# A change to a kernel

A Trainium2 kernel in raw Bass. Each change is traced through the code before it is run; then its result is given, and at the end why.

## The inputs

From the reference program:

~~~python
kernel_name = 'mk_adj_preln_d2_adj_r2_1492f6'
_drawn_inputs = setup_inputs
def setup_inputs(seed: int=0):
    np.random.seed(seed)
    _w = jnp.asarray
    def _rec_inputs():
        import jax
        import jax.numpy as jnp
        _gk = jax.random.key(seed)
        x = -0.0005207 + 1.001 * jax.random.normal(jax.random.fold_in(_gk, 1), (8192, 128), jnp.float32)
        _a = jax.random.bernoulli(jax.random.fold_in(_gk, 2), 0.000244141, (8192, 8192))
        _a = jnp.logical_or(_a, jnp.swapaxes(_a, -1, -2))
        _a = jnp.logical_or(_a, jnp.eye(8192, dtype=bool))
        _af = _a.astype(jnp.float32)
        adj = _af
        return (x, adj)
    x, adj = _rec_inputs()
    def _L0_gnn_setup():
        import jax, jax.numpy as jnp
        import numpy as np
        NEG_INF = -9000000000000000.0
        ALPHA = 0.2
        key = jax.random.key(seed)
        ks = jax.random.split(key, 8)
        N, F = (4096, 128)
        h = jax.random.normal(ks[0], (N, F), dtype=jnp.float32)
        adj = jax.random.randint(ks[1], (N, N), 0, 2).astype(jnp.float32)
        W = jax.random.normal(ks[2], (F, F), dtype=jnp.float32) * 0.05
        a = jax.random.normal(ks[3], (2 * F, 1), dtype=jnp.float32) * 0.05
        w_ih = jax.random.normal(ks[4], (3 * F, F), dtype=jnp.float32) * 0.05
        w_hh = jax.random.normal(ks[5], (3 * F, F), dtype=jnp.float32) * 0.05
        b_ih = jax.random.normal(ks[6], (3 * F,), dtype=jnp.float32) * 0.05
        b_hh = jax.random.normal(ks[7], (3 * F,), dtype=jnp.float32) * 0.05
        return {'h': h, 'adj': adj, 'W': W, 'a': a, 'w_ih': w_ih, 'w_hh': w_hh, 'b_ih': b_ih, 'b_hh': b_hh}
    _L0_gnn_all = _L0_gnn_setup()
    _L0_gnn_in = {k: v for k, v in _L0_gnn_all.items() if k in ('W', 'a', 'w_ih', 'w_hh', 'b_ih', 'b_hh')}
    del _L0_gnn_all
    def _L1_gnn_setup():
        import jax, jax.numpy as jnp
        import numpy as np
        N_NODES = 8192
        D_FEAT = 128
        key = jax.random.key(seed)
        k1, k2, k3 = jax.random.split(key, 3)
        x = jax.random.normal(k1, (N_NODES, D_FEAT), dtype=jnp.float32)
        adj_matrix = jax.random.uniform(k2, (N_NODES, N_NODES), dtype=jnp.float32) / N_NODES
        W = jax.random.normal(k3, (D_FEAT, D_FEAT), dtype=jnp.float32) / np.sqrt(D_FEAT)
        b = jnp.zeros((D_FEAT,), dtype=jnp.float32)
        return {'x': x, 'adj_matrix': adj_matrix, 'W': W, 'b': b}
    _L1_gnn_all = _L1_gnn_setup()
    _L1_gnn_in = {k: v for k, v in _L1_gnn_all.items() if k in ('W', 'b')}
    del _L1_gnn_all
    return {'x': x, 'adj': adj, 'L0_gnn_W': _L0_gnn_in['W'], 'L0_gnn_a': _L0_gnn_in['a'], 'L0_gnn_w_ih': _L0_gnn_in['w_ih'], 'L0_gnn_w_hh': _L0_gnn_in['w_hh'], 'L0_gnn_b_ih': _L0_gnn_in['b_ih'], 'L0_gnn_b_hh': _L0_gnn_in['b_hh'], 'L1_gnn_W': _L1_gnn_in['W'], 'L1_gnn_b': _L1_gnn_in['b']}
def setup_inputs(seed=0):
    import zlib
    import numpy as np
    out = dict(_drawn_inputs(seed))
    spreads = {'L1_gnn_b': (0.0, 0.1)}
    factors = {'L0_gnn_a': 8.0, 'L0_gnn_b_hh': 4.693}
    for name, (base, spread) in spreads.items():
        noise = np.random.default_rng([zlib.crc32(name.encode()), seed]).standard_normal(out[name].shape)
        drawn = base * np.exp(spread * noise) if base else spread * noise
        out[name] = jnp.asarray(drawn.astype(out[name].dtype))
    for name, factor in factors.items():
        out[name] = (out[name] * factor).astype(out[name].dtype)
    return out
~~~

## The kernel

This version passes the check below. Parts that the changes do not touch are left out, as marked.

~~~python
from contextlib import ExitStack
import concourse.bass as bass
from concourse import mybir
N = 8192
F = 128
P = 128
NT = N // P
CH = 2048
NC = N // CH
GC = 512
NG = N // GC
GPC = CH // GC
# ... lines 13 to 16 left out
SLOPE = 0.2
# ... lines 18 to 20 left out
NS = NT // 2
HALF = N // 2
PLANES = 16
GROUPS = N // PLANES
# ... lines 25 to 30 left out
ROWW = F + 3
# ... lines 32 to 35 left out
FINE = 3072.0
# ... lines 37 to 49 left out
AX = mybir.AxisListType
def graph_layers(nc, xb, adj, w, wt, a, w_ih, w_hh, wiht, whht, b_ih, b_hh, w1, w1t, b1, out):
    outer = ExitStack()
    with outer:
# ... lines 54 to 57 left out
        edge_lists(nc, sem, q_out, redo, xb, adj, w, wt, a, wiht, whht, b_ih, b_hh, w1t, b1, out)
# ... lines 59 to 66 left out
def edge_lists(nc, sem, q_out, redo, xb, adj, w, wt, a, wiht, whht, b_ih, b_hh, w1t, b1, out):
    ctx = ExitStack()
    with ctx:
# ... lines 70 to 73 left out
        X = [sb(f"X{b}", [P, HALF]) for b in range(4)]
        H = sb("H", [P, NT, F])
        WG = sb("WG", [P, NT, ROWW])
        ATF = sb("ATF", [P, 4 * CAP])
        JK = sb("JK", [P, 1024])
# ... lines 79 to 93 left out
        onesb = sb("onesb", [P, P], bf16)
        ident = sb("ident", [P, P])
        identh = sb("identh", [P, P], f16)
        lessb = sb("lessb", [P, P], bf16)
        ones = sb("ones", [P, P])
        wext = sb("wext", [P, F + 2])
        BB = sb("BB", [P, 4 * F])
        DW = sb("DW", [P, PLANES, P], bf16)
        GROW = sb("GROW", [P, GROUPS], bf16)
# ... lines 103 to 139 left out
        SHL = sb("SHL", [P, NT, 2])
        WS = sb("WS", [P, NT])
# ... lines 142 to 146 left out
        kt = sb("kt", [P, 4])
        odd = sb("odd", [P, 4])
        bad = sb("bad", [P, 10])
# ... lines 150 to 153 left out
        hTq = [ATF[:, 512 * b:512 * (b + 1)] for b in range(4)]
# ... lines 155 to 172 left out
        z0, z1 = JK[:, 740:740 + NT], JK[:, 804:804 + NT]
        dmb = JK[:, 870:870 + P]
# ... lines 175 to 180 left out
        ht_d = nc.dram_tensor("h_columns", [P, N], f32).ap()
# ... lines 182 to 189 left out
        V = bank[0:2]
# ... lines 191 to 198 left out
        GP = ps("GP", 1024)
        GQ = ps("GQ")
        TGh = TG[:, 0:256].bitcast(f16).rearrange("p (k f) -> p k f", f=256)
        GP3 = GP[:, :].rearrange("p (t f) -> p t f", f=512)
# ... lines 203 to 208 left out
        p_tr, p_ht, p_wh, p_ev = sem("p_tr"), sem("p_ht"), sem("p_wh"), sem("p_ev")
        p_hout, p_htout, p_tab = sem("p_hout"), [sem(f"p_hto{b}") for b in range(4)], sem("p_tab")
        p_dm, p_dmt, p_k, p_self, p_exp, p_gw, p_bb, p_flag = (
            sem(n) for n in ("p_dm", "p_dmt", "p_k", "p_self", "p_exp", "p_gw", "p_bb", "p_flag"))
# ... lines 213 to 229 left out
            if value > 0:
                eng.wait_ge(s, value)
# ... lines 232 to 240 stand in the diff
                for q in range(8):
                    sp.dma_start(H[:, q * 8:(q + 1) * 8, :], xb[:, q * 8:(q + 1) * 8, :]).then_inc(p_x[q], 16)
                def x_load(h):
                    t = h // 2
                    if h >= 4:
                        n = place(h - 4)
                        if n is None:
                            sp.wait_ge(c_half, h - 3)
                            sp.wait_ge(g_dx, (h - 4) // 2 + 1)
# ... lines 250 to 261 stand in the diff
                bias_row(BH, b_hh[0:2 * F])
                sp.wait_ge(p_con, 1)
# ... lines 264 to 270 stand in the diff
                    if k > 0:
                        sp.wait_ge(p_ev, k)
                        sp.wait_ge(p_one, 2)
                        sp.dma_start(tab_t[:, 4 * k - 4:4 * k, :], WG[:, 4 * k - 4:4 * k, :]).then_inc(p_tab, 16)
                sp.wait_ge(p_ev, 16)
                sp.dma_start(tab_t[:, 60:64, :], WG[:, 60:64, :]).then_inc(p_tab, 16)
                sp.wait_ge(p_hout, 128)
                for b in range(4):
                    sp.wait_ge(p_htout[b], 64)
                def rows_load(q):
                    u = q % 2
                    wait(sp, d_upd, 4 * (q - 1))
                    wait(sp, g_hl, q - 1)
                    if q == 0:
                        sp.wait_ge(p_gw, 3)
                        sp.wait_ge(p_wa, 1)
                    sp.dma_start(XT[u].rearrange("p (t f) -> p t f", f=F), xb[:, 2 * q:2 * q + 2, :]).then_inc(r_in[u], 16)
                    sp.dma_start(HS[u].rearrange("p (t f) -> p t f", f=F), h_d[:, 2 * q:2 * q + 2, :]).then_inc(r_in[u], 16)
                    sp.dma_start(HT[u], ht_d[:, q * 256:(q + 1) * 256]).then_inc(r_in[u], 16)
                def g_store(q):
                    sp.wait_ge(a_g, q + 1)
# ... lines 292 to 306 stand in the diff
                        sp.wait_ge(c_half, 2 * NT)
                        sp.wait_ge(g_dx, NT)
# ... lines 309 to 313 left out
                    sp.dma_start(X[k % 4][:, :], adj[t * P:(t + 1) * P, (k % 2) * HALF:(k % 2 + 1) * HALF]).then_inc(
# ... lines 315 to 325 left out
            def _(pool):
                nc.gpsimd.memset(B1[:, :], 0.0).then_inc(p_con, 1)
                nc.gpsimd.memset(ident[:, :], 0.0).then_inc(p_id, 1)
                nc.gpsimd.memset(ones[:, :], 1.0)
                nc.gpsimd.memset(epst, EPS)
                nc.gpsimd.memset(half, -0.5)
                nc.gpsimd.memset(onesb[:, :], 1.0).then_inc(p_one, 1)
                pool.wait_ge(p_id, 1)
                nc.gpsimd.affine_select(out=ident[:, :], in_=ident[:, :], compare_op=ALU.not_equal, fill=1.0,
                                        base=0, pattern=[[-1, P]], channel_multiplier=1).then_inc(p_id, 1)
                nc.gpsimd.memset(WG[:, :, F + 2:F + 3], 1.0).then_inc(p_one, 1)
# ... lines 337 to 347 left out
                nc.gpsimd.memset(GROW[:, :], 0.0).then_inc(p_con, 1)
                deviation(2)
                for b in range(PLANES):
                    nc.gpsimd.tensor_scalar(DW[:, b, :], ident[:, :], 2.0 ** (LOWBITS + b), None, ALU.mult).then_inc(p_con, 1)
                    if b == 8:
                        deviation(3)
                nc.gpsimd.tensor_scalar(lessb[:, :], ident[:, :], -1.0, None, ALU.mult).then_inc(p_con, 1)
# ... lines 355 to 361 left out
                nc.gpsimd.affine_select(out=TRI[:, :], in_=ones[:, :], compare_op=ALU.is_gt, fill=0.0, base=0,
                                        pattern=[[1, P]], channel_multiplier=-1).then_inc(p_con, 1)
                nc.gpsimd.affine_select(out=BID[:, :], in_=ident[:, :], compare_op=ALU.not_equal, fill=-1.0, base=1,
                                        pattern=[[-1, P]], channel_multiplier=1).then_inc(p_con, 1)
                nc.gpsimd.tensor_copy(identh[:, :], ident[:, :]).then_inc(p_con, 1)
# ... lines 367 to 373 left out
                nc.gpsimd.tensor_tensor(GW[:, 1, :, :], wrawv, GW[:, 0, :, :], ALU.subtract).then_inc(p_gw, 1)
# ... lines 375 to 387 left out
                                g_e[q % 3], 16)
                def deviation_2(q):
# ... lines 390 to 396 stand in the diff
                        pool.wait_ge(x_in[h % 4], (h // 4 + 1) * 16)
                        block = X[h % 4][:, at:at + P]
# ... lines 399 to 405 left out
                    nc.gpsimd.tensor_tensor(DX[q % 2][:, u, :], block, DW[:, t // 4, :], ALU.mult).then_inc(g_dx, 1)
                def hidden_low(q):
                    pool.wait_ge(a_hh, q + 1)
                    nc.gpsimd.tensor_tensor(HH[:, 1, :], HT[q % 2], HH[:, 0, :], ALU.subtract).then_inc(g_hl, 1)
# ... lines 410 to 419 stand in the diff
                        gather(n - 1)
                for u in range(2):
# ... lines 422 to 432 left out
            def _(act):
# ... lines 434 to 440 left out
                act.dma_start(w1T[:, :], w1t).then_inc(wt_in, 16)
                def column(k):
# ... lines 443 to 448 stand in the diff
                        WG[:, k * 4:k * 4 + 4, 0:F + 2].rearrange("p (b t) f -> p b t f", t=2),
                        A3[k % 2][:, :, 0:2 * (F + 2)].rearrange("p b (t f) -> p b t f", f=F + 2),
                        ACT.Copy).then_inc(p_ev, 1)
                for q in range(8):
# ... lines 453 to 458 left out
                    if q > 0:
                        features(2 * q - 1)
# ... lines 461 to 468 stand in the diff
                        return
                    act.wait_ge(x_in[h % 4], (h // 4 + 1) * 16)
                    if n == 0:
                        act.wait_ge(p_hout, 128)
                    wait(act, a_nz, n)
                    nc.scalar.activation(J8, Xu[h % 4], ACT.Sign, accum_out=NZ[:, h:h + 1]).then_inc(a_nz, 1)
                def offsets(q):
                    act.wait_ge(o_pe, q + 1)
                    wait(act, m_pe, q - 1)
                    if q < 2:
                        act.wait_ge(p_con, CONSTS)
                        act.wait_ge(p_self, 7)
                    nc.scalar.activation(M[q % 2][:, :, SLOTS:SLOTS + 1].rearrange("p u c -> p (u c)"), OFFP, ACT.Copy)
                    nc.scalar.activation(M[q % 2][:, :, SLOTS + 2:SLOTS + 4], SHL[:, 2 * q:2 * q + 2, :], ACT.Copy).then_inc(
# ... lines 483 to 489 left out
                def edge_weights(q):
                    act.wait_ge(d_att, 3 * q + 3)
                    wait(act, d_oh, q - 1)
                    nc.scalar.activation(WE[q % 2][:, :], DF[:, :], ACT.Exp).then_inc(a_w, 1)
                def hidden_high(q):
                    act.wait_ge(r_in[q % 2], (q // 2 + 1) * 48)
                    wait(act, g_pe, q)
                    nc.scalar.activation(HH[:, 0, :], HT[q % 2], ACT.Copy).then_inc(a_hh, 1)
                def gate_bias(q):
                    wait(act, d_tmp, 2 * q)
                    if q == 0:
                        act.wait_ge(p_flag, 2)
                        act.wait_ge(p_bb, 2)
                    nc.scalar.activation(GP3[:, :, :], BB[:, :].rearrange("p (o f) -> p o f", o=1).to_broadcast(
                        [P, 2, 4 * F]), ACT.Copy).then_inc(a_bias, 1)
                def attended_high(q):
                    act.wait_ge(d_nrm, 2 * q + 1)
                    wait(act, t_pe, q)
                    for u in range(2):
                        ins = nc.scalar.activation(hpp[:, 0, u * F:(u + 1) * F], AG3[:, u, 0:F], ACT.Copy,
                                                   scale=rden[:, 2 * q + u:2 * q + u + 1])
                    ins.then_inc(a_hi, 1)
                def attended_columns(q):
                    act.wait_ge(t_pe, q + 1)
                    wait(act, g_pe, q)
                    nc.scalar.activation(hpT[:, :, :], TGh, ACT.Copy).then_inc(a_hp, 1)
                def gate_values(q):
                    act.wait_ge(g_pe, q + 1)
                    wait(act, d_upd, 4 * q)
                    nc.scalar.activation(rz[:, :, :], GP3[:, :, F:3 * F], ACT.Tanh, scale=0.5 / WSCALE).then_inc(a_rz, 1)
                def candidate(q):
                    act.wait_ge(d_tmp, 2 * q + 2)
                    nc.scalar.activation(nn[:, :, :], tmp[:, :, :], ACT.Tanh, scale=1.0 / WSCALE).then_inc(a_nn, 1)
                def normed_columns(q):
                    act.wait_ge(n_pe, q + 1)
                    wait(act, j_pe, q)
                    nc.scalar.activation(h2T[:, :], GQ[:, 256:512], ACT.Relu).then_inc(a_h2, 1)
                def rows_out(q):
                    act.wait_ge(j_pe, q + 1)
                    wait(act, g_out[q % 2], 16 * (q // 2))
# ... lines 530 to 564 stand in the diff
                    nc.scalar.activation(J8, Xu[k % 4], ACT.Sign, accum_out=NZ[:, h:h + 1]).then_inc(a_nz, 1)
            @block.vector
            def _(dve):
# ... lines 568 to 580 left out
                def normalised(q):
# ... lines 582 to 585 left out
                    for t in range(q * 8, q * 8 + BY_DVE):
                        ins = nc.vector.tensor_scalar(H[:, t, :], H[:, t, :], mvx[:, t, 0:1], rsx[:, t:t + 1], ALU.subtract,
# ... lines 588 to 592 left out
                for q in range(8):
# ... lines 594 to 596 left out
                    if q == 0:
                        dve.wait_ge(p_wa, 1)
                        nc.vector.tensor_copy(wext[:, 0:2], GP[:, 0:2]).then_inc(p_ab, 1)
                    if q == 3:
                        dve.wait_ge(p_con, 3)
                        nc.vector.memset(GROW[0:1, :], -TOP).then_inc(p_con, 1)
                        nc.vector.memset(GROW[32:33, 256:512], 256.0).then_inc(p_con, 1)
                        for k in range(2):
                            nc.vector.tensor_copy(GROW[64:65, 256 * k:256 * k + 256], IOT[64:65, 0:256]).then_inc(p_con, 1)
# ... lines 606 to 628 left out
                def decode(q):
# ... lines 630 to 635 left out
                    nc.vector.tensor_scalar(GI[:, :, :], KI[:, :, :], GROUPS - 1, None, ALU.bitwise_and).then_inc(d_dec, 1)
                    nc.vector.tensor_scalar(TI[:, :, :], KI[:, :, :], LOWBITS, None, ALU.arith_shift_right).then_inc(d_dec, 1)
                    dve.wait_ge(d_dec, at + 2)
                    nc.vector.tensor_scalar(GG[:, :, :], GI[:, :, :], 1.0 - 127.0 * GROUPS, None, ALU.add).then_inc(d_dec, 1)
                    dve.wait_ge(d_dec, at + 3)
                    nc.vector.tensor_scalar(r0, TI[:, :, :], TOP / GROUPS, None, ALU.add).then_inc(d_dec, 1)
# ... lines 642 to 645 left out
                    nc.vector.tensor_tensor(r1, r0, PW[:, :, :], ALU.subtract).then_inc(d_dec, 1)
# ... lines 647 to 669 left out
                    nc.vector.tensor_reduce(DEG[:, 2 * q:2 * q + 2], VL[:, :, :], AX.X, ALU.add).then_inc(d_dec, 1)
                def compare(q):
                    dve.wait_ge(a_off, q + 1)
                    wait(dve, e_pe, q - 1)
                    if q == 0:
                        dve.wait_ge(p_con, CONSTS)
                        for b in range(4):
                            dve.wait_ge(p_htout[b], 64)
# ... lines 678 to 683 left out
                def select(q):
# ... lines 685 to 689 left out
                    nc.vector.tensor_tensor(KK[:, :], POSC[:, :], col(SLOTS), ALU.subtract).then_inc(d_sel, 1)
# ... lines 691 to 697 left out
                    nc.vector.tensor_reduce(J1[:, :], PR[:, :, :], AX.X, ALU.add).then_inc(d_sel, 1)
# ... lines 699 to 703 left out
                    nc.vector.tensor_reduce(SS[q % 2][:, :], EX[:, :, SLOTS + 2:SLOTS + 4], AX.X, ALU.add).then_inc(d_sel, 1)
                    dve.wait_ge(d_sel, at + 8)
                    nc.vector.tensor_scalar(ZM[:, :], SS[q % 2][:, :], kt[:, 2:3], None, ALU.add).then_inc(d_sel, 1)
                    dve.wait_ge(d_sel, at + 9)
                    nc.vector.scalar_tensor_tensor(LRM[q % 2][:, :], ZM[:, :], SLOPE, ZM[:, :], ALU.mult, ALU.max).then_inc(
                        d_sel, 1)
                def scores(q):
                    dve.wait_ge(g_e[q % 3], (q // 3 + 1) * 160)
                    wait(dve, a_w, q)
                    dve.wait_ge(d_sel, 10 * q + 10)
                    nc.vector.tensor_tensor(ZE[:, :], SS[q % 2][:, :],
                                            GB[q % 3][:, :, 1:2].rearrange("p e c -> p (e c)"), ALU.add).then_inc(d_att, 1)
                    dve.wait_ge(d_att, 3 * q + 1)
                    nc.vector.scalar_tensor_tensor(ZE[:, :], ZE[:, :], SLOPE, ZE[:, :], ALU.mult, ALU.max).then_inc(d_att, 1)
                    dve.wait_ge(d_att, 3 * q + 2)
                    nc.vector.tensor_tensor(DF[:, :], ZE[:, :], LRM[q % 2][:, :], ALU.subtract).then_inc(d_att, 1)
                def onehot(q):
                    wait(dve, ag_pe, q - 1)
                    if q == 0:
                        dve.wait_ge(p_exp, 1)
# ... lines 724 to 735 left out
                def attended_scale(q):
                    dve.wait_ge(ag_pe, q + 1)
                    nc.vector.reciprocal(rden[:, 2 * q:2 * q + 2], AG3[:, :, F:F + 1].rearrange("p u f -> p (u f)")).then_inc(
                        d_nrm, 1)
                def attended_low(q):
                    dve.wait_ge(a_hi, q + 1)
                    for u in range(2):
                        ins = nc.vector.scalar_tensor_tensor(hpp[:, 1, u * F:(u + 1) * F], AG3[:, u, 0:F],
                                                             rden[:, 2 * q + u:2 * q + u + 1],
                                                             hpp[:, 0, u * F:(u + 1) * F], ALU.mult, ALU.subtract)
                    ins.then_inc(d_nrm, 1)
                def gate_sum(q):
                    dve.wait_ge(a_rz, q + 1)
                    wait(dve, a_nn, q)
                    nc.vector.scalar_tensor_tensor(tmp[:, :, :], rz[:, :, 0:F], 1.0, GP3[:, :, 3 * F:4 * F], ALU.add,
                                                   ALU.mult).then_inc(d_tmp, 1)
                    dve.wait_ge(d_tmp, 2 * q + 1)
                    nc.vector.scalar_tensor_tensor(tmp[:, :, :], tmp[:, :, :], 0.5, GP3[:, :, 0:F], ALU.mult,
                                                   ALU.add).then_inc(d_tmp, 1)
                def update(q):
# ... lines 756 to 761 left out
                    nc.vector.scalar_tensor_tensor(x1v, HS[u].rearrange("p (t f) -> p t f", f=F), 0.0, nn[:, :, :],
                                                   ALU.max, ALU.subtract).then_inc(d_upd, 1)
# ... lines 764 to 780 left out
                def normed(q):
                    dve.wait_ge(g_rs, q + 1)
                    wait(dve, n_pe, q)
                    for t in range(2):
                        ins = nc.vector.tensor_scalar(h2n[:, t * F:(t + 1) * F], X1[q % 2][:, t * F:(t + 1) * F],
                                                      mv[:, t, 0:1], rstd[:, t:t + 1], ALU.subtract, ALU.mult)
                    ins.then_inc(d_h2, 1)
                def own_rows(q):
                    dve.wait_ge(a_g, q + 1)
                    dve.wait_ge(ag_pe, q + 1)
                    for u in range(2):
                        t = 2 * q + u
# ... lines 793 to 820 stand in the diff
                    if 0 <= n - 1 < NS:
# ... lines 822 to 853 stand in the diff
                    wait(dve, l_pe, t - 3)
                    for e in range(KT5):
# ... lines 856 to 864 left out
                def late_ones(k):
# ... lines 866 to 868 left out
                    nc.vector.tensor_scalar(Y[0][:, :], X[k % 4][:, :], 1.0, 0.0, ALU.is_equal, ALU.add, saturate=False,
                                            accum_out=ON[:, k:k + 1]).then_inc(d_on, 1)
                def examine():
                    nc.vector.tensor_reduce(bad[:, 2:3], rden[:, :], AX.X, ALU.max).then_inc(k_v, 1)
                    nc.vector.tensor_tensor(bad[:, 5:6], kt[:, 2:3], bad[:, 5:6], ALU.subtract).then_inc(k_v, 1)
                    nc.vector.tensor_reduce(bad[:, 0:1], END[:, :], AX.X, ALU.max).then_inc(k_v, 1)
# ... lines 875 to 878 left out
                    nc.vector.tensor_reduce(bad[:, 1:2], JK[:, 0:6 * F], AX.X, ALU.max).then_inc(k_v, 1)
                def tally():
                    dve.wait_ge(a_nz, 2 * NT)
                    nc.vector.tensor_reduce(odd[:, 0:1], NZ[:, :], AX.X, ALU.add).then_inc(k_v, 1)
                    nc.vector.tensor_reduce(odd[:, 1:2], DEG[:, :], AX.X, ALU.add).then_inc(k_v, 1)
                    nc.vector.tensor_reduce(odd[:, 2:3], DG[:, :], AX.X, ALU.add).then_inc(k_v, 1)
                    if unseen:
# ... lines 886 to 888 left out
                        nc.vector.tensor_tensor(ON3, NZ3, ON3, ALU.subtract).then_inc(k_v, 1)
# ... lines 890 to 892 left out
                    nc.vector.tensor_tensor(odd[:, 0:1], odd[:, 0:1], odd[:, 1:2], ALU.subtract).then_inc(k_v, 1)
                    dve.wait_ge(k_v, 11)
                    nc.vector.tensor_tensor(odd[:, 0:1], odd[:, 0:1], odd[:, 2:3], ALU.subtract).then_inc(k_v, 1)
                    nc.vector.tensor_reduce(odd[:, 1:2], ON[:, :], AX.X, ALU.add).then_inc(k_v, 1)
                def judge():
                    dve.wait_ge(k_pe, 1)
                    nc.vector.tensor_reduce(bad[:, 3:4], GP[:, 0:1], AX.X, ALU.max).then_inc(k_v, 1)
                    nc.vector.tensor_reduce(bad[:, 4:5], GP[:, P:2 * P], AX.X, ALU.max).then_inc(k_v, 1)
                    nc.vector.tensor_reduce(bad[:, 6:7], GP[:, 1:2], AX.X, ALU.max).then_inc(k_v, 1)
                    dve.wait_ge(k_v, 16)
                    nc.vector.tensor_scalar(bad[:, 7:8], bad[:, 0:1], float(CAP), None, ALU.is_le).then_inc(k_v, 1)
                    limits = ((1, WMOST), (2, 2.0 ** 24), (3, 0.5), (4, WNORM), (5, SPREAD), (6, 0.5))
                    for n, (at, limit) in enumerate(limits):
                        dve.wait_ge(k_v, 17 + n)
                        nc.vector.scalar_tensor_tensor(bad[:, 7:8], bad[:, at:at + 1], limit, bad[:, 7:8], ALU.is_le,
                                                       ALU.mult).then_inc(k_v, 1)
                    dve.wait_ge(k_v, 23)
                    nc.vector.tensor_scalar(bad[:, 8:9], bad[:, 7:8], 0.5, None, ALU.is_lt).then_inc(k_v, 1)
# ... lines 911 to 928 left out
            def _(pe):
                pe.wait_ge(w_in, 64)
                nc.tensor.matmul(GP[:, 0:2], wtt, acol, start=True, stop=True).then_inc(p_wa, 1)
                def weighted(k):
                    pe.wait_ge(p_ht, k + 1)
                    wait(pe, p_ev, k - 1)
                    for b in range(2):
                        for d in range(2):
                            at = d * (F + 2)
                            i = (b * 2 + d) * F
                            ins = nc.tensor.matmul(bank[(2 * k + b) % 4][:, at:at + F + 2], hTq[k % 4][:, i:i + F],
# ... lines 940 to 943 left out
                for k in range(16):
# ... lines 945 to 947 left out
                    wait(pe, p_ht, k - 1)
                    for t in range(4):
                        ins = nc.tensor.transpose(TP[k % 2][:, t * F:(t + 1) * F], H[:, k * 4 + t, :], ident[:, :])
                    ins.then_inc(p_tr, 1)
# ... lines 952 to 965 stand in the diff
                    if d == 0:
                        wait(pe, d_top, 4 * (t - 2) + 1)
                    if n is None:
                        pe.wait_ge(x_in[h % 4], (h // 4 + 1) * 16)
                    else:
# ... lines 971 to 977 stand in the diff
                        pe.wait_ge(g_dx, t + 1)
                        at = t % 4 * P
                        nc.tensor.matmul(V[u][:, at:at + P], lessb[:, :], DX[t // 2 % 2][:, u, :], start=False, stop=False,
                                         skip_group_check=True)
                        nc.tensor.matmul(V[u], onesb[:, :], GROW[:, :], start=False, stop=True,
                                         skip_group_check=True).then_inc(c_v, 1)
                def prefix(q):
                    pe.wait_ge(d_dec, 18 * q + 18)
                    wait(pe, d_sel, 10 * (q - 1) + 8)
                    for u in range(2):
                        nc.tensor.matmul(DGP[:, u:u + 1], DX[q % 2][:, u, :], onesb[:, 0:1], start=True, stop=True)
                    nc.tensor.matmul(OFFP, TRI[:, :], DEG[:, 2 * q:2 * q + 2], start=True, stop=True).then_inc(o_pe, 1)
                def differences(q):
                    pe.wait_ge(a_dg, q + 1)
                    nc.tensor.matmul(DMP, BID[:, :], M[q % 2][:, :, :].rearrange("p u c -> p (u c)"), start=True,
                                     stop=True).then_inc(m_pe, 1)
                def expand(q):
                    pe.wait_ge(a_dm, q + 1)
                    pe.wait_ge(d_cmp, q + 1)
                    for u in range(2):
                        for e in range(KT5):
                            ins = nc.tensor.matmul(EX[:, KT5 * u + e, :], AT[q % 2][:, u, e * P:(e + 1) * P],
                                                   DMS[q % 2][:, u, :], start=True, stop=True)
                    ins.then_inc(e_pe, 1)
                def aggregate(q):
                    pe.wait_ge(d_oh, q + 1)
                    wait(pe, d_nrm, 2 * q)
                    for u in range(2):
                        nc.tensor.matmul(AG3[:, u, :], SD[q % 2][:, u, :], WG[:, 2 * q + u, 2:F + 3], start=True, stop=False)
                        for e in range(KT5 * u, KT5 * (u + 1)):
                            ins = nc.tensor.matmul(AG3[:, u, :], SW[q % 2][:, e, :], GB[q % 3][:, e, 2:F + 3], start=False,
                                                   stop=(e == KT5 * (u + 1) - 1))
                    ins.then_inc(ag_pe, 1)
                def attended(q):
                    pe.wait_ge(d_nrm, 2 * q + 2)
                    wait(pe, a_hp, q)
                    for part in range(2):
                        for t in range(2):
                            ins = nc.tensor.transpose(TGh[:, part, t * F:(t + 1) * F], hpp[:, part, t * F:(t + 1) * F],
                                                      identh[:, :])
                    ins.then_inc(t_pe, 1)
                def gates(q):
# ... lines 1020 to 1022 left out
                    for t in range(2):
                        at = GP[:, t * 512:(t + 1) * 512]
# ... lines 1025 to 1033 left out
                def normed(q):
                    pe.wait_ge(d_h2, q + 1)
                    wait(pe, a_g, q)
                    for t in range(2):
                        ins = nc.tensor.transpose(GQ[:, 256 + t * F:256 + (t + 1) * F], h2n[:, t * F:(t + 1) * F],
                                                  ident[:, :])
                    ins.then_inc(n_pe, 1)
                def projected(q):
                    pe.wait_ge(a_h2, q + 1)
                    wait(pe, a_g, q)
                    for t in range(2):
                        at = GQ[:, t * F:(t + 1) * F]
                        nc.tensor.matmul(at, ones[:, :], B1[:, :], start=(t == 0), stop=False, skip_group_check=True)
                        ins = nc.tensor.matmul(at, h2T[:, t * F:(t + 1) * F], w1T[:, :], start=False, stop=(t == 1),
                                               skip_group_check=True)
                    ins.then_inc(j_pe, 1)
# ... lines 1050 to 1077 stand in the diff
                    wait(pe, d_out, t - 3)
                    for e in range(KT5):
                        ins = nc.tensor.matmul(bank[t % 4][:, 0:F], SU[t % 4][:, e, :], GR[t % 6][:, e, :], start=(e == 0),
# ... lines 1081 to 1083 left out
                nc.tensor.matmul(GP[:, 0:2], ones[:, :], odd[:, 0:2], start=True, stop=True)
                nc.tensor.matmul(GP[:, P:2 * P], ones[:, :], tmp[:, 0, :], start=True, stop=True).then_inc(k_pe, 1)
                pe.wait_ge(k_v, 24)
                nc.tensor.matmul(TG[0:1, 0:1], bad[:, 8:9], ones[:, 0:1], start=True, stop=True).then_inc(k_all, 1)
def any_adjacency(nc, outer, xb, adj, w, a, w_ih, w_hh, b_ih, b_hh, w1, b1, out):
    x_t = xb.rearrange("p t f -> t p f")
    out_t = out.rearrange("p t f -> t p f")
    adj_t = adj.rearrange("(t p) n -> t p n", p=P)
    ctx = ExitStack()
    with ctx:
# ... lines 1094 to 1104 left out
        ident = sb("ident", [P, P])
        ones = sb("ones", [1, P])
# ... lines 1107 to 1135 left out
        scol = sb("scol", [P, 1])
# ... lines 1137 to 1147 left out
        GP = ps("GP")
# ... lines 1149 to 1152 left out
        with nc.Block() as block:
# ... lines 1154 to 1168 left out
            def _(pool):
                nc.gpsimd.memset(ident[:, :], 0.0).then_inc(s_id, 1)
                nc.gpsimd.memset(ones[:, :], 1.0).then_inc(s_id, 1)
# ... lines 1172 to 1194 left out
            def _(dve):
# ... lines 1196 to 1207 left out
                nc.vector.tensor_copy(bias[:, :], GP[:, :]).then_inc(s_v, 1)
# ... lines 1209 to 1305 left out
        with nc.Block() as block:
# ... lines 1307 to 1327 left out
            def _(dve):
# ... lines 1329 to 1342 left out
                def maximum(e, u):
                    wait(dve, a_v, (e + 1) * NC)
                    nc.vector.tensor_reduce(mx[:, :], mx4[:, :], AX.X, ALU.max).then_inc(a_max, 1)
# ... lines 1346 to 1351 left out
                def leaky(e, u, c):
                    dve.wait_ge(a_x, e * NC + c + 1)
                    z = Z[u][:, c * CH:(c + 1) * CH]
                    nc.vector.scalar_tensor_tensor(z, z, SLOPE, z, ALU.mult, ALU.max).then_inc(a_l, 1)
# ... lines 1356 to 1454 left out
            def _(act):
                def add(e, u, c):
                    act.wait_ge(a_v, e * NC + c + 1)
                    z = Z[u][:, c * CH:(c + 1) * CH]
                    nc.scalar.activation(z, z, ACT.Identity, bias=scol[:, :]).then_inc(a_x, 1)
                def add_max(e):
                    act.wait_ge(a_max, e * KM + 1)
                    nc.scalar.activation(mxs[:, :], mx[:, :], ACT.Identity, bias=scol[:, :]).then_inc(a_ms, 1)
                def exp(e, u, c):
# ... lines 1464 to 1467 left out
                    nc.scalar.activation(z, z, ACT.Exp, bias=nm[:, :], accum_out=rs[u][:, c:c + 1]).then_inc(a_p, 1)
# ... lines 1469 to 1511 left out
            def _(pe):
# ... lines 1513 to 1530 left out
                def gru(g, part):
                    if part == 0:
                        pe.wait_ge(g_v, g * KV + 3)
                        nc.tensor.transpose(TG[:, 0:F], hp[:, :], ident[:, :])
                        nc.tensor.transpose(TG[:, F:2 * F], hs[:, :], ident[:, :]).then_inc(g_p, 1)
# ... lines 1536 to 1541 left out
                    elif part == 2:
                        pe.wait_ge(g_v, g * KV + 12)
                        nc.tensor.transpose(TG[:, 0:F], hp[:, :], ident[:, :]).then_inc(g_p, 1)
                    else:
                        pe.wait_ge(g_a, g * KA + 4)
                        nc.tensor.matmul(GP[:, 0:F], gT[:, 0:F], w1T[:, :], start=True, stop=True).then_inc(g_p, 1)
# ... lines 1548 to 1659 left out
~~~

## The check

Each version is built for the chip and then run in the instruction-level simulator with its race detector on. The run must end, and the outputs must be finite and agree with the reference within bounds. A version can fail by a data race, a semaphore race, a deadlock, NaN or inf, wrong values, a read of memory that it has not written, or a refusal by the build. The simulator fills memory that was never written with NaN and refuses most reads of bytes that still belong to an earlier tile.

## Change 1, to the kernel above

~~~diff
--- before.py
+++ after.py
@@ -232,9 +232,11 @@
         late = [t for t in range(NT) if LATE and t % LATE == LATE - 1]
         seen = [h for h in range(2 * NT) if h // 2 not in late]
         unseen = [h for h in range(2 * NT) if h // 2 in late]
-        SLOTS_N = NS + 6
+        SLOTS_N = NS + 4
         def place(h):
             return seen.index(h) if h in seen else None
+        def side(h):
+            return h % 2 ^ h // NT
         with nc.Block() as block:
             @block.sync
             def _(sp):
@@ -250,12 +252,11 @@
                         else:
                             sp.wait_ge(d_y, n + 1)
                             sp.wait_ge(a_nz, n + 1)
-                    sp.dma_start(X[h % 4][:, :], adj[t * P:(t + 1) * P, (h % 2) * HALF:(h % 2 + 1) * HALF]).then_inc(
+                    sp.dma_start(X[h % 4][:, :], adj[t * P:(t + 1) * P, side(h) * HALF:(side(h) + 1) * HALF]).then_inc(
                         x_in[h % 4], 16)
                 def bias_row(dst, src):
                     sp.dma_start(dst, src.rearrange("(o n) -> o n", o=1).to_broadcast([P, src.shape[0]])).then_inc(b_in, 16)
-                for h in range(4):
-                    x_load(h)
+                x_load(0)
                 bias_row(BB[:, 0:F], b_ih[2 * F:3 * F])
                 bias_row(BB[:, F:3 * F], b_ih[0:2 * F])
                 bias_row(BB[:, 3 * F:4 * F], b_hh[2 * F:3 * F])
@@ -264,7 +265,8 @@
                 sp.dma_start(B1[0:1, :], b1.rearrange("(o n) -> o n", o=1)).then_inc(b_in, 16)
                 for k in range(16):
                     sp.wait_ge(p_ht, k + 1)
-                    sp.dma_start(ht_d[:, k * 512:(k + 1) * 512], hTq[k % 4][:, :]).then_inc(p_htout[k % 4], 16)
+                    if k in (5, 9, 13):
+                        x_load(k // 4)
                     if k % 2:
                         q = k // 2
                         sp.dma_start(h_d[:, q * 8:(q + 1) * 8, :], H[:, q * 8:(q + 1) * 8, :]).then_inc(p_hout, 16)
@@ -292,15 +294,16 @@
                     sp.dma_start(g_t[:, 2 * q:2 * q + 2, :], GT[q % 2][:, :].rearrange("p (t f) -> p t f", f=F)).then_inc(
                         g_out[q % 2], 16)
                 for n in range(SLOTS_N):
-                    for h in (4 * n + 4, 4 * n + 5, 4 * n + 6):
+                    if 0 <= n - 4 < NS:
+                        g_store(n - 4)
+                    for h in (4 * n + 4, 4 * n + 5):
                         if h < 2 * NT:
                             x_load(h)
-                    if 0 <= n - 2 < NS:
-                        rows_load(n - 2)
-                    if 4 * n + 7 < 2 * NT:
-                        x_load(4 * n + 7)
-                    if 0 <= n - 5 < NS:
-                        g_store(n - 5)
+                    if 0 <= n - 1 < NS:
+                        rows_load(n - 1)
+                    for h in (4 * n + 6, 4 * n + 7):
+                        if h < 2 * NT:
+                            x_load(h)
                 def late_load(k):
                     t = unseen[k] // 2
                     if k < 4:
@@ -390,7 +393,7 @@
                     pool.wait_ge(d_st, 4 * q + 4)
                     nc.gpsimd.tensor_tensor(rstd, ve, half, ALU.pow).then_inc(g_rs, 1)
                 def own_columns(t):
-                    q, u, h = t // 2, t % 2, 2 * t + t // 32
+                    q, u, h = t // 2, t % 2, 2 * t
                     at = t * P % HALF
                     n = place(h)
                     if n is None:
@@ -410,10 +413,10 @@
                 for n in range(SLOTS_N):
                     if n < NS:
                         own_columns(2 * n)
+                    if 0 <= n - 2 < NS:
+                        hidden_low(n - 2)
                     if 0 <= n - 3 < NS:
-                        hidden_low(n - 3)
-                    if 0 <= n - 4 < NS:
-                        deviation_2(n - 4)
+                        deviation_2(n - 3)
                     if n < NS:
                         own_columns(2 * n + 1)
                     if 0 <= n - 1 < NS:
@@ -443,6 +446,8 @@
                     act.wait_ge(p_tr, k + 1)
                     wait(act, p_htout[k % 4], k // 4 * 16)
                     nc.scalar.activation(hTq[k % 4][:, :], TP[k % 2][:, :], ACT.Relu).then_inc(p_ht, 1)
+                    act.wait_ge(p_ht, k + 1)
+                    act.dma_start(ht_d[:, k * 512:(k + 1) * 512], hTq[k % 4][:, :]).then_inc(p_htout[k % 4], 16)
                 def features(k):
                     act.wait_ge(p_wh, k + 1)
                     nc.scalar.activation(
@@ -461,8 +466,6 @@
                     column(2 * q + 1)
                     features(2 * q)
                 features(15)
-                act.wait_ge(p_self, 6)
-                nc.scalar.activation(WS[:, :], z0, ACT.Exp).then_inc(p_exp, 1)
                 def nonzeros(h):
                     n = place(h)
                     if n is None:
@@ -530,35 +533,37 @@
                     wait(act, d_xg, q - 1)
                     nc.scalar.activation(GT[q % 2][:, :], GQ[:, 0:256], ACT.Copy).then_inc(a_g, 1)
                 for n in range(SLOTS_N):
+                    if 0 <= n - 3 < NS:
+                        gate_values(n - 3)
                     if n < NS:
                         nonzeros(4 * n)
-                    if 0 <= n - 4 < NS:
-                        candidate(n - 4)
+                        nonzeros(4 * n + 1)
+                    if n == 1:
+                        act.wait_ge(p_self, 6)
+                        nc.scalar.activation(WS[:, :], z0, ACT.Exp).then_inc(p_exp, 1)
                     if 0 <= n - 1 < NS:
                         offsets(n - 1)
                     if 0 <= n - 3 < NS:
-                        hidden_high(n - 3)
-                        attended_high(n - 3)
-                    if n < NS:
-                        nonzeros(4 * n + 1)
-                    if 0 <= n - 3 < NS:
-                        gate_bias(n - 3)
+                        candidate(n - 3)
+                    if 0 <= n - 2 < NS:
+                        edge_weights(n - 2)
                     if 0 <= n - 1 < NS:
                         row_steps(n - 1)
-                    if 0 <= n - 3 < NS:
-                        attended_columns(n - 3)
-                    if 0 <= n - 5 < NS:
-                        normed_columns(n - 5)
+                    if 0 <= n - 2 < NS:
+                        hidden_high(n - 2)
+                        gate_bias(n - 2)
                     if n < NS:
                         nonzeros(4 * n + 2)
+                    if 0 <= n - 3 < NS:
+                        normed_columns(n - 3)
                     if 0 <= n - 2 < NS:
-                        edge_weights(n - 2)
-                    if 0 <= n - 3 < NS:
-                        gate_values(n - 3)
-                    if 0 <= n - 5 < NS:
-                        rows_out(n - 5)
+                        attended_high(n - 2)
                     if n < NS:
                         nonzeros(4 * n + 3)
+                    if 0 <= n - 3 < NS:
+                        rows_out(n - 3)
+                    if 0 <= n - 2 < NS:
+                        attended_columns(n - 2)
                 for k, h in enumerate(unseen):
                     act.wait_ge(x_in[k % 4], (NT // 2 + k // 4 + 1) * 16)
                     act.wait_ge(a_nz, len(seen) + k)
@@ -793,28 +798,29 @@
                         ins = nc.vector.scalar_tensor_tensor(XG[:, t, :], GT[q % 2][:, u * F:(u + 1) * F], DG[:, t:t + 1],
                                                              X1[q % 2][:, u * F:(u + 1) * F], ALU.mult, ALU.add)
                     ins.then_inc(d_xg, 1)
-                dve.wait_ge(p_ev, 16)
-                scol = WG[:, :, 0:1].rearrange("p t f -> p (t f)")
-                dcol = WG[:, :, 1:2].rearrange("p t f -> p (t f)")
-                nc.vector.tensor_reduce(bad[:, 6:7], dcol, AX.X, ALU.max).then_inc(p_dm, 1)
-                dve.wait_ge(p_dm, 1)
-                nc.vector.tensor_scalar(dmb, ones[:, :], bad[:, 6:7], None, ALU.mult).then_inc(p_dm, 1)
-                nc.vector.tensor_reduce(bad[:, 5:6], dcol, AX.X, ALU.min)
-                nc.vector.tensor_tensor(z0, scol, dcol, ALU.add).then_inc(p_self, 1)
-                nc.vector.tensor_scalar(SHL[:, :, 0:1].rearrange("p t c -> p (t c)"), scol, FINE, FINE, ALU.add,
-                                        ALU.subtract).then_inc(p_self, 1)
-                dve.wait_ge(p_self, 2)
-                nc.vector.scalar_tensor_tensor(z0, z0, SLOPE, z0, ALU.mult, ALU.max).then_inc(p_self, 1)
-                dve.wait_ge(p_dmt, 1)
-                nc.vector.tensor_reduce(kt[:, 2:3], GP[:, 0:P], AX.X, ALU.max).then_inc(p_k, 1)
-                dve.wait_ge(p_k, 1)
-                nc.vector.tensor_scalar(z1, scol, kt[:, 2:3], None, ALU.add).then_inc(p_self, 1)
-                dve.wait_ge(p_self, 4)
-                nc.vector.scalar_tensor_tensor(z1, z1, SLOPE, z1, ALU.mult, ALU.max).then_inc(p_self, 1)
-                dve.wait_ge(p_self, 5)
-                nc.vector.tensor_tensor(z0, z0, z1, ALU.subtract).then_inc(p_self, 1)
-                nc.vector.tensor_tensor(SHL[:, :, 1:2].rearrange("p t c -> p (t c)"), scol,
-                                        SHL[:, :, 0:1].rearrange("p t c -> p (t c)"), ALU.subtract).then_inc(p_self, 1)
+                def self_terms():
+                    dve.wait_ge(p_ev, 16)
+                    scol = WG[:, :, 0:1].rearrange("p t f -> p (t f)")
+                    dcol = WG[:, :, 1:2].rearrange("p t f -> p (t f)")
+                    nc.vector.tensor_reduce(bad[:, 6:7], dcol, AX.X, ALU.max).then_inc(p_dm, 1)
+                    dve.wait_ge(p_dm, 1)
+                    nc.vector.tensor_scalar(dmb, ones[:, :], bad[:, 6:7], None, ALU.mult).then_inc(p_dm, 1)
+                    nc.vector.tensor_reduce(bad[:, 5:6], dcol, AX.X, ALU.min)
+                    nc.vector.tensor_tensor(z0, scol, dcol, ALU.add).then_inc(p_self, 1)
+                    nc.vector.tensor_scalar(SHL[:, :, 0:1].rearrange("p t c -> p (t c)"), scol, FINE, FINE, ALU.add,
+                                            ALU.subtract).then_inc(p_self, 1)
+                    dve.wait_ge(p_self, 2)
+                    nc.vector.scalar_tensor_tensor(z0, z0, SLOPE, z0, ALU.mult, ALU.max).then_inc(p_self, 1)
+                    dve.wait_ge(p_dmt, 1)
+                    nc.vector.tensor_reduce(kt[:, 2:3], GP[:, 0:P], AX.X, ALU.max).then_inc(p_k, 1)
+                    dve.wait_ge(p_k, 1)
+                    nc.vector.tensor_scalar(z1, scol, kt[:, 2:3], None, ALU.add).then_inc(p_self, 1)
+                    dve.wait_ge(p_self, 4)
+                    nc.vector.scalar_tensor_tensor(z1, z1, SLOPE, z1, ALU.mult, ALU.max).then_inc(p_self, 1)
+                    dve.wait_ge(p_self, 5)
+                    nc.vector.tensor_tensor(z0, z0, z1, ALU.subtract).then_inc(p_self, 1)
+                    nc.vector.tensor_tensor(SHL[:, :, 1:2].rearrange("p t c -> p (t c)"), scol,
+                                            SHL[:, :, 0:1].rearrange("p t c -> p (t c)"), ALU.subtract).then_inc(p_self, 1)
                 for n in range(SLOTS_N):
                     if n < NS:
                         ones_of(4 * n)
@@ -822,32 +828,34 @@
                         top(2 * n - 2)
                         top(2 * n - 1)
                         decode(n - 1)
+                    if n == 1:
+                        self_terms()
+                    if 0 <= n - 3 < NS:
+                        gate_sum(n - 3)
                     if n < NS:
                         ones_of(4 * n + 1)
+                    if 0 <= n - 2 < NS:
+                        scores(n - 2)
+                    if 0 <= n - 1 < NS:
+                        compare(n - 1)
                     if 0 <= n - 3 < NS:
-                        attended_scale(n - 3)
-                    if 0 <= n - 5 < NS:
-                        normed(n - 5)
-                    if 0 <= n - 3 < NS:
-                        attended_low(n - 3)
+                        update(n - 3)
+                    if 0 <= n - 2 < NS:
+                        onehot(n - 2)
                     if n < NS:
                         ones_of(4 * n + 2)
                     if 0 <= n - 1 < NS:
-                        compare(n - 1)
+                        select(n - 1)
+                    if 0 <= n - 3 < NS:
+                        normed(n - 3)
                     if 0 <= n - 2 < NS:
-                        scores(n - 2)
-                    if 0 <= n - 4 < NS:
-                        update(n - 4)
+                        attended_scale(n - 2)
                     if n < NS:
                         ones_of(4 * n + 3)
                     if 0 <= n - 2 < NS:
-                        onehot(n - 2)
-                    if 0 <= n - 1 < NS:
-                        select(n - 1)
-                    if 0 <= n - 3 < NS:
-                        gate_sum(n - 3)
-                    if 0 <= n - 5 < NS:
-                        own_rows(n - 5)
+                        attended_low(n - 2)
+                    if 0 <= n - 4 < NS:
+                        own_rows(n - 4)
                 def unweighted(t):
                     if t == 0:
                         dve.wait_ge(ag_pe, NS)
@@ -952,14 +960,15 @@
                     if k > 0:
                         weighted(k - 1)
                 weighted(15)
-                pe.wait_ge(p_dm, 2)
-                nc.tensor.transpose(GP[:, 0:P], dmb, ident[:, :]).then_inc(p_dmt, 1)
                 pe.wait_ge(p_ev, 16)
                 pe.wait_ge(p_con, CONSTS)
-                pe.wait_ge(p_k, 1)
-                for k in range(2):
-                    nc.tensor.matmul(GP[:, k * 512:(k + 1) * 512], onesb[:, :], GROW[:, :], start=True, stop=True).then_inc(
-                        p_flag, 1)
+                def most_column():
+                    pe.wait_ge(p_dm, 2)
+                    nc.tensor.transpose(GP[:, 0:P], dmb, ident[:, :]).then_inc(p_dmt, 1)
+                    pe.wait_ge(p_k, 1)
+                    for k in range(2):
+                        nc.tensor.matmul(GP[:, k * 512:(k + 1) * 512], onesb[:, :], GROW[:, :], start=True,
+                                         stop=True).then_inc(p_flag, 1)
                 def codes(h):
                     t, d, n = h // 2, h % 2, place(h)
                     u = t % 2
@@ -971,7 +980,7 @@
                         pe.wait_ge(d_y, n + 1)
                     half_row = Xh[h % 4] if n is None else Y[n % 4]
                     for k in range(8):
-                        ins = nc.tensor.matmul(V[u], DW[:, 8 * d + k, :], half_row[:, k * GROUPS:(k + 1) * GROUPS],
+                        ins = nc.tensor.matmul(V[u], DW[:, 8 * side(h) + k, :], half_row[:, k * GROUPS:(k + 1) * GROUPS],
                                                start=(d == 0 and k == 0), stop=False, skip_group_check=True)
                     ins.then_inc(c_half, 1)
                     if d == 1:
@@ -1050,28 +1059,28 @@
                 for n in range(SLOTS_N):
                     if n < NS:
                         codes(4 * n)
+                    if n == 1:
+                        most_column()
                     if 0 <= n - 1 < NS:
                         prefix(n - 1)
                     if n < NS:
                         codes(4 * n + 1)
-                    if 0 <= n - 3 < NS:
-                        attended(n - 3)
-                    if 0 <= n - 5 < NS:
-                        normed(n - 5)
+                    if 0 <= n - 1 < NS:
+                        differences(n - 1)
+                        expand(n - 1)
+                    if 0 <= n - 2 < NS:
+                        aggregate(n - 2)
                     if n < NS:
                         codes(4 * n + 2)
-                    if 0 <= n - 1 < NS:
-                        differences(n - 1)
                     if 0 <= n - 3 < NS:
-                        gates(n - 3)
-                    if 0 <= n - 5 < NS:
-                        projected(n - 5)
-                    if 0 <= n - 1 < NS:
-                        expand(n - 1)
+                        normed(n - 3)
                     if n < NS:
                         codes(4 * n + 3)
+                    if 0 <= n - 3 < NS:
+                        projected(n - 3)
                     if 0 <= n - 2 < NS:
-                        aggregate(n - 2)
+                        attended(n - 2)
+                        gates(n - 2)
                 for t in range(NT):
                     pe.wait_ge(d_su, t + 1)
                     pe.wait_ge(g_r[t % 6], (t // 6 + 1) * 16 * KT5)
~~~

### Trace

1. Hunks in order.
   - `SLOTS_N` goes from NS+6 to NS+4 = 36, and `side(h)` is new.
   - `x_load` addresses its half by `side(h)`. Only `x_load(0)` comes first; loads 1 to 3 move to k = 5, 9, 13.
   - The `ht_d` store leaves SP and goes into ACT's `column`.
   - The SP slot body is reordered: rows at n-1, `g_store` at n-4.
   - `own_columns` uses `h = 2 * t`. Pool runs `hidden_low(n-2)` and `deviation_2(n-3)`.
   - ACT's `WS` exponential moves to n == 1, and ACT's slots are reordered.
   - DVE's self terms become `self_terms()` at n == 1, and its slots are reordered.
   - PE's GP transpose and flag matmuls become `most_column()` at n == 1, `codes` uses `8 * side(h) + k`, and its slots are reordered.

2. Does the half swap stay consistent? NT = 64.
   - h=0 gives side 0 and h=63 gives side 1. h=64 gives 0^1 = 1, h=65 gives 1^1 = 0, h=127 gives 0.
   - Block t=31 has columns 3968..4095, the low half; h=62 is side 0.
   - Block t=32 has columns 4096 up, the high half; h=64 is side 1 and `at` = 0. t=63 gives h=126, side 1.
   - `codes` multiplies plane `8*side+k` with columns `k*512` of that half, matching the planes. `start=(d == 0 and k == 0)` stays on the first matmul issued.
   - The late pass loads both halves of a row by `k % 2` and sums them, so the swap does not reach it.

3. The moved `ht_d` store. `column(k)` waits `p_htout[k%4] >= k//4*16`, writes hTq[k%4], then waits `p_ht >= k+1` before issuing the DMA.
   - k=0..3 waits 0, k=4 waits 16, k=15 waits 48. The final total is 64 each, which SP and `compare` want.
   - Every new DMA on one semaphore follows the full 16 of the last one. The Trainium skill, on DMA, says only the full increment proves landing, and that holds here.
   - PE's last read of hTq[k%4] is `weighted(k-4)`. It precedes transpose k on PE, and `column(k)` waits `p_tr >= k+1`.

4. SP before the slots. k=5, 9, 13 give `x_load(1)`, `(2)`, `(3)`, none with a wait. Each x_in therefore counts 16 before slot 0, and 32 loads per buffer before the late pass, which matches the `NT // 2` in the late pass.

5. What left with the removed DVE block? `p_ev >= 16`, `p_dmt` and `p_k` used to precede `ones_of(0)`.
   - Y and J8 could overlap H. ACT's first `nonzeros` waits `p_hout >= 128`, whose last DMA follows `p_ht >= 16` and so all transposes.
   - The opening of `ones_of` is left out. The SP read of H was not ordered by `p_ev` in the old code either, so any guard it needs is not the removed one.
   - `compare(0)` still follows `self_terms` and its `p_ev >= 16`, plus the p_htout waits.

6. `self_terms` counts. p_self rises z0 1, SHL 2, z0 3, z1 4, z1 5, z0 6, SHL 7.
   - ACT waits 6 for the exponential and 7 in `offsets(0)`, both in slot 1. `onehot(0)` in slot 2 waits `p_exp`.
   - z0 and z1 are JK 740..867 and dmb is 870..997. The scratch views of `decode` are left out, and `decode(0)` now precedes these writes; nothing printed shows a decode result kept there.
   - Outside `self_terms`, kt[:, 2:3] is first needed in `select(0)`, later in the same slot.

7. Slot 1 handshake: can PE and DVE lock?
   - PE runs `codes(4)`, needing `ones_of(4)` and d_top 1. DVE issues `ones_of(4)` and `top(0)` before `self_terms`, and the tops need only slot 0's c_v.
   - PE waits p_dm 2 and DVE supplies it. DVE waits p_dmt 1, reads GP and gives p_k. PE then writes both GP banks with `start=True` over 512 columns each.
   - `gate_bias(0)` in slot 2 waits `p_flag >= 2`, so the bias cannot be overwritten and the written-bits are set.

8. Middle slot n=10 for deadlock, with X 40..43 loaded in SP slot 9 and rows 8 also in SP slot 9.
   - ACT `gate_values(7)` needs `gates(7)`, PE slot 9. DVE `gate_sum(7)` follows from a_rz.
   - PE `prefix(9)` needs `decode(9)` and most of `select(8)`. ACT `offsets(9)` then opens `compare(9)`.
   - `candidate(7)` needs d_tmp 16, already given; `update(7)` follows.
   - `scores(8)` precedes `edge_weights(8)`, then `onehot(8)` and `aggregate(8)`.
   - `row_steps(9)` needs `differences(9)`. `expand(9)` needs `compare(9)`, and `select(9)` follows.
   - Pool `hidden_low(8)` needs `hidden_high(8)`, whose g_pe wait of 8 is met in slot 9. `deviation_2(7)` needs `update(7)`, and DVE `normed(7)` follows.
   - PE `normed(7)`, ACT `normed_columns(7)`, PE `projected(7)` and ACT `rows_out(7)` chain forward.
   - DVE `attended_scale(8)`, ACT `attended_high(8)`, `attended_low(8)`, PE `attended(8)`, ACT `attended_columns(8)` and `gates(8)` close the slot. No edge points backwards.

9. SP slot 10. `g_store(6)` needs `rows_out(6)`, ACT slot 9. `x_load(44)` needs `ones_of(40)` and `nonzeros(40)`. `rows_load(9)` waits d_upd 32, which is `update(7)`, and g_hl 8, which is `hidden_low(7)`. Compute slot 10 needs nothing from SP slot 10. `rows_out(7)` wants the store of q=5, from SP slot 9.

10. Buffer reuse.
    - `gate_bias(8)` waits d_tmp 16, so GP has been read by `gate_sum(7)`; `gate_values(7)` came earlier.
    - `rows_load(9)` overwrites buffer 1 of q=7 after its readers by the two waits.
    - `own_rows(6)` at the end of slot 10 precedes `update(8)` in slot 11, the distance of two updates that X1[2] allows.

11. PSUM banks under the new order. Skill: two engines must not meet in one bank and quadrant.
    - OFFP, DMP and EX: `prefix` waits for the EX reads (`10 * (q - 1) + 8`), `differences` waits a_dg and `expand` waits a_dm.
    - AG3 is held by `d_nrm 2*q`. TGh is held by a_hp, and `attended(8)` comes after ACT's `row_steps(9)` through attended_high.
    - GQ: `normed` and `projected` wait a_g q. `projected` also waits a_h2, so its `start` follows the read of columns 256..511.

12. Y reuse after the `own_columns` change. For t >= 32 the reader moves from odd to even h. The wait in `ones_of` is left out; the old reader used both parities, so a parity-free wait is plausible but not shown. SP's `(h - 4) // 2 + 1` covers unseen rows for either parity.

13. Last trips. n=34 runs `rows_out(31)` and `deviation_2(31)`; n=35 runs `own_rows(31)` and `g_store(31)`. All q = 0..31 are covered by 36 slots. For `rows_load(0)`, now at n=1, `p_gw >= 3` and `p_wa >= 1` still stand.

14. Weighing. No printed line yields a certain fault. The riskiest new access is `most_column` on GP inside the loop, closed by `act.wait_ge(p_flag, 2)` and `pe.wait_ge(p_k, 1)`. What remains is a race through left-out aliases or the `ones_of` guard. The forecast is a pass.

Verdict before the run: it passes the check (chance of passing: 80 in 100).

### Result

The version passed the check. It also gave the right result on a Trainium2 chip.

## Why change 1 passed

A near version deadlocked:

~~~text
DeadlockException: Deadlock detected!
simulate(): machine quiescent with 8 timeline(s) still parked — deadlock:
  Core 0: SP waits for ACT, ACT waits for DVE, DVE waits for SP.
  The program has branches, so an instruction said to be still to come may never run.
  Core 0: SP is stuck at I-148 (DMACopy, kernel.py:255): a_nz (Sem192) is 0 and must be >= 1. ACT I-3543 (Activation, kernel.py:479) would add 1, but comes 2 instructions after I-3540, where ACT is stuck; 127 more instructions would add to it.
[cut]
~~~

From that version to this one:

~~~diff
--- before.py
+++ after.py
@@ -467,6 +467,4 @@
                     features(2 * q)
                 features(15)
-                act.wait_ge(p_self, 6)
-                nc.scalar.activation(WS[:, :], z0, ACT.Exp).then_inc(p_exp, 1)
                 def nonzeros(h):
                     n = place(h)
@@ -541,4 +539,7 @@
                         nonzeros(4 * n)
                         nonzeros(4 * n + 1)
+                    if n == 1:
+                        act.wait_ge(p_self, 6)
+                        nc.scalar.activation(WS[:, :], z0, ACT.Exp).then_inc(p_exp, 1)
                     if 0 <= n - 1 < NS:
                         offsets(n - 1)
~~~

The risky place is the first slots, because `self_terms()` now runs on DVE only at `n == 1`, after `ones_of(0)` to `ones_of(4)`. Its sixth `p_self` increment releases ACT's `act.wait_ge(p_self, 6)`.

In the near version that wait stood before every `nonzeros`. The message shows SP at a DMACopy with a_nz 0 and needing 1. That is `sp.wait_ge(a_nz, n + 1)` in `x_load(4)`. ACT is stuck at I-3540, two instructions before I-3543, the first `nonzeros`, which would add that 1. DVE waits for SP, and its own line is cut. It is likely in `ones_of(4)`, which needs the fifth half-row load and comes before `self_terms()`. So the cycle is load 4, `nonzeros(0)`, `p_self`, `ones_of(4)`, load 4.

In this version the wait and `nc.scalar.activation(WS[:, :], z0, ACT.Exp)` stand under `if n == 1:`, after `nonzeros(4 * n + 1)`. ACT gives a_nz in slot 0 without `p_self`, load 4 goes out, and DVE reaches `self_terms()`. PE supplies `p_dmt` from `most_column()` after `codes(4)`. The first user of the exponential, `onehot(0)`, comes on DVE in slot 2.

The rule is that an in-order engine must not wait for work queued behind something it has yet to release. It follows from the code and the message.

The trace in hindsight. The forecast was right. Steps 6 and 7 come closest: step 6 places the `p_self` 6 wait in slot 1, and step 7 runs that slot for PE and DVE. Neither asks whether ACT feeds `x_load(4)` before it waits, though `sp.wait_ge(a_nz, n + 1)` is printed and step 9 uses the same wait for a middle slot. The real risk was therefore only partly closed.



Steps 5, 6 and 12 rest on left-out lines: the opening of `ones_of`, the scratch of `decode`, and the Y guard. The dependence of step 9 on `nonzeros(40)` assumes that row is not late. The passed check found no race there, and the chip gave the right result.

To carry over. When a producer block moves from before a loop into one of its slots, move every wait on it behind the work that lets the producer's engine reach that slot. Trace the first loads across all engines, including those that only release buffers.
